# A change to a kernel

A Trainium2 kernel in Tile. Each change is traced through the code before it is run; then its result is given, and at the end why.

## The inputs

From the reference program:

~~~python
kernel_name = 'mk_conv_attn_hybrid_d4_conv_nhwc96_4543e3'
~~~

The reference program's inputs, by name, type and shape:

~~~text
x: float32 [4, 64, 64, 96]
L0_conv_in_proj_w: float32 [384, 96]
L0_conv_conv_w: float32 [192, 1, 3, 3]
L0_conv_conv_b: float32 [192]
L0_conv_x_proj_w: float32 [4, 38, 192]
L0_conv_dt_w: float32 [4, 192, 6]
L0_conv_dt_b: float32 [4, 192]
L0_conv_A_logs: float32 [768, 16]
L0_conv_Ds: float32 [768]
L0_conv_ln_w: float32 [192]
L0_conv_ln_b: float32 [192]
L0_conv_out_proj_w: float32 [96, 192]
L1_conv_in_proj_w: float32 [384, 96]
L1_conv_conv_w: float32 [192, 1, 3, 3]
L1_conv_conv_b: float32 [192]
L1_conv_x_proj_weight: float32 [4, 38, 192]
L1_conv_dt_projs_weight: float32 [4, 192, 6]
L1_conv_dt_projs_bias: float32 [4, 192]
L1_conv_A_logs: float32 [768, 16]
L1_conv_Ds: float32 [768]
L1_conv_ln_gamma: float32 [192]
L1_conv_ln_beta: float32 [192]
L1_conv_out_proj_w: float32 [96, 192]
L2_attn_Wqkv: float32 [96, 288]
L2_attn_bqkv: float32 [288]
L2_attn_Wff: float32 [96, 96]
L2_attn_bff: float32 [96]
L2_ffn_W1: float32 [384, 96]
L2_ffn_b1: float32 [384]
L2_ffn_W2: float32 [96, 384]
L2_ffn_b2: float32 [96]
L3_attn_Wqkv: float32 [96, 288]
L3_attn_bqkv: float32 [288]
L3_attn_Wff: float32 [96, 96]
L3_attn_bff: float32 [96]
L3_ffn_W1: float32 [384, 96]
L3_ffn_b1: float32 [384]
L3_ffn_W2: float32 [96, 384]
L3_ffn_b2: float32 [96]
~~~

## The kernel

This version passes the check below. Parts that the changes do not touch are left out, as marked.

~~~python
from contextlib import ExitStack
import concourse.bass as bass
import concourse.tile as tile
from concourse import mybir
from concourse.masks import make_identity
from concourse._compat import with_exitstack
F32 = mybir.dt.float32
F16 = mybir.dt.float16
BF16 = mybir.dt.bfloat16
F8 = mybir.dt.float8e5
AF = mybir.ActivationFunctionType
ALU = mybir.AluOpType
C = 96
D = 192
N = 16
R = 6
K = 4
HW = 64
L = HW * HW
T = 512
NT = L // T
TB = 1024
NTB = L // TB
J = 3
NG = 2
GN = N // NG
MANUAL = {mybir.EngineType.PE, mybir.EngineType.DVE, mybir.EngineType.Activation, mybir.EngineType.Pool}
POOL_N = (1, 4, 7, 10, 13)
@with_exitstack
def kernel_body(ctx: ExitStack, tc: tile.TileContext, ins, out, layers=(0, 1, 2, 3)):
    nc = tc.nc
    NB = out.shape[0]
    wp = ctx.enter_context(tc.tile_pool(name="wp", bufs=1))
    sp = ctx.enter_context(tc.tile_pool(name="sp", bufs=1))
    ps = ctx.enter_context(tc.tile_pool(name="ps", bufs=1, space=bass.MemoryType.PSUM))
    dr = ctx.enter_context(tc.tile_pool(name="dr", bufs=1, space=bass.MemoryType.DRAM))
    def st(shape, dtype, tag, bufs, name=None):
        return sp.tile(shape, dtype, tag=tag, name=name or tag, bufs=bufs)
    def psB():
        return ps.tile([128, TB], F32, tag="psB", name="psB", bufs=2)
    def psY():
        return ps.tile([128, TB], F32, tag="psY", name="psY", bufs=1)
    def psM(shape):
        return ps.tile(shape, F32, tag="psM", name="psM", bufs=2)
    def rep(shape, name):
        return st(shape, F32, "rep", 11, name)
    def flow(shape, name, dtype=F32):
        return st(shape, dtype, "flow", 6, name)
    def part(shape, name):
        return st(shape, F32, "part", 4, name)
    def wide(shape, name):
        return st(shape, F32, "wide", 4, name)
    def thin(shape, name):
        return st(shape, F32, "thin", 3, name)
    def small(shape, name, dtype=F32):
        return st(shape, dtype, name, 2, name)
    ident = wp.tile([128, 128], F32, tag="ident", name="ident")
    make_identity(nc, ident)
    mhalf = wp.tile([128, 32], F32, tag="mhalf", name="mhalf")
    nc.vector.memset(mhalf, -0.5)
    gmat = wp.tile([C, C], F32, tag="gmat", name="gmat")
    nc.sync.dma_start(gmat, ins["c_gmat"])
    hmask = wp.tile([C, C], F32, tag="hmask", name="hmask")
    nc.sync.dma_start(hmask, ins["c_hmask"])
# ... lines 65 to 68 left out
    sel = wp.tile([96, N, 128], BF16, tag="sel", name="sel")
# ... lines 70 to 75 left out
    ident8 = wp.tile([128, 128], F8, tag="ident8", name="ident8")
    nc.vector.tensor_copy(ident8, ident, saturate=False)
    fold = wp.tile([128, 64], F32, tag="fold", name="fold")
    nc.vector.tensor_add(fold, ident[:, 0:64], ident[:, 64:128])
    minus = wp.tile([96, 2 * N], BF16, tag="minus", name="minus")
    nc.vector.tensor_scalar_mul(minus, m32[0:96], -1.0)
    def per_channel(name, cols, src, tag):
        t = wp.tile([128, J, cols], F32, tag=tag, name=tag)
        for i in range(2):
            nc.sync.dma_start(t[64 * i : 64 * i + 64], src.rearrange("(j c) k -> c j k", c=64))
        return t
    def scan_weights(li):
        p = f"L{li}_"
        a = wp.tile([128, K, J, N // 2], F32, tag=p + "a", name=p + "a")
        for h in range(2):
            for k in range(K):
                for j in range(J):
                    nc.sync.dma_start(
                        a[64 * h : 64 * h + 64, k, j],
                        ins[p + "alog"][k].rearrange("(j c) (q h) -> h j c q", c=64, h=2)[h, j],
                    )
        nc.scalar.activation(a, a, AF.Exp)
        nc.vector.tensor_scalar_mul(a, a, -1.0)
        return {"a": a, "dtb": per_channel("dtb", K, ins[p + "dtb"], p + "dtb")}
    W = {li: scan_weights(li) for li in layers if li < 2}
    def conv_weights(li):
        p = f"L{li}_"
        w = {"cb": per_channel("cb", 1, ins[p + "cb"], p + "cb")}
        wf = w["wf"] = st([C, 9, D], F32, "wf", 1)
        nc.sync.dma_start(wf, ins[p + "cw"].partition_broadcast(C))
        wx = thin([C, D], "wx")
        nc.sync.dma_start(wx, ins[p + "win"][:, 0:D])
        nc.vector.tensor_mul(wf, wf, wx.unsqueeze(1).broadcast_to([C, 9, D]))
        wz = w["wz"] = st([C, D], F32, "wz", 1)
        nc.sync.dma_start(wz, ins[p + "win"][:, D:])
        return w
    def tail_weights(li):
        p = f"L{li}_"
        lnw, lnb, ds = (per_channel(n, m, ins[p + n], p + n) for n, m in (("lnw", 1), ("lnb", 1), ("ds", K)))
        ow = st([128, J, C], F32, "w1", 1, "ow")
        dsum = small([128, J, 1], "dsum")
        dg = st([128, J, 128], F32, "dg", 1)
        for i in range(2):
            nc.sync.dma_start(ow[64 * i : 64 * i + 64], ins[p + "ow"].rearrange("(j c) o -> c j o", c=64))
        nc.vector.reduce_sum(dsum, ds, axis=mybir.AxisListType.X)
        for j in range(J):
            nc.vector.tensor_scalar_mul(dg[:, j, :], ident, dsum[:, j, :])
        return {"ow": ow, "lnw": lnw, "lnb": lnb, "dg": dg}
    def mlp_weights():
        at = [li for li in layers if li >= 2]
        n = max(len(at), 1)
        w1 = st([C, n, 4 * C], F8, "wz", 1, "w1q")
        b1f = st([128, n, 3], F32, "b1f", 1)
        held = st([128, n * (6 * C + 1) + n * 3 * C // 4], F32, "wf", 1, "pj")
        pj = held[:, 0 : n * (6 * C + 1)].rearrange("p (n c) -> p n c", n=n)
        w2 = held[:, n * (6 * C + 1) :].bitcast(F8).rearrange("p (n m c) -> p n m c", n=n, m=3)
        def quantized(q, src, shape):
            t = wide(shape, "wq")
            nc.sync.dma_start(t, src)
            yield False
            yield False
            nc.vector.tensor_copy(q, t, saturate=False)
        for a, li in enumerate(at):
            p = f"L{li}_"
            nc.sync.dma_start(pj[0:C, a, 0 : 2 * C], ins[p + "wqkv"][:, C:])
            nc.sync.dma_start(pj[C : C + 1, a, 0 : 2 * C], ins[p + "bqkv"][:, C:])
            nc.sync.dma_start(pj[0 : C + 1, a, 2 * C : 3 * C + 1], ins[p + "wqt"])
            nc.sync.dma_start(pj[0:C, a, 3 * C + 1 : 4 * C + 1], ins[p + "wff"])
            nc.sync.dma_start(pj[C : C + 1, a, 4 * C + 1 : 5 * C + 1], ins[p + "bff"])
            yield from quantized(w1[:, a], ins[p + "w1"], [C, 4 * C])
            yield from quantized(w2[:, a], ins[p + "w2"].rearrange("(m p) c -> p m c", p=128), [128, 3, C])
            b1 = small([128, 3], "b1q", F8)
            yield from quantized(b1, ins[p + "b1"], [128, 3])
            nc.vector.tensor_copy(b1f[:, a], b1)
            b2 = small([128, C], "b2q", F8)
            yield from quantized(b2, ins[p + "b2"].partition_broadcast(128), [128, C])
            nc.vector.tensor_copy(pj[:, a, 5 * C + 1 :], b2)
            W[li] = {"pj": pj[0 : C + 1, a], "w1": w1[:, a], "w2": w2[:, a], "b1f": b1f[:, a],
                     "b2f": pj[:, a, 5 * C + 1 :]}
    MORE = 2
    eps = wp.tile([128, 1], F32, tag="eps", name="eps")
    nc.vector.memset(eps, 1e-5)
    def conv_pieces(w, xin, xc, zg, done):
        norms = []
        for i in range(2):
            stats = small([C, NT, 6], "gst")
            for t in range(NT):
                xb = thin([C, T], "xb")
                nc.sync.dma_start(xb, xin[i][:, t * T : (t + 1) * T])
                if t:
                    yield False
                nc.vector.bn_stats(stats[:, t, :], xb)
            mv = small([C, 2], "gmv")
            nc.vector.bn_aggr(mv, stats)
            yield False
# ... lines 171 to 188 left out
            shift = small([C, 1], f"gshift{i}")
            nc.vector.scalar_tensor_tensor(shift, mean, -1.0, scale, ALU.mult, ALU.mult)
            norms.append((scale, shift))
        rows = T // HW
        def load(t):
            pads = []
            for i in range(2):
                r0, r1 = t * rows - 1, (t + 1) * rows + 1
                lo, hi = max(r0, 0), min(r1, HW)
                pad = wide([C, rows + 2, HW + 2], "pad")
                nc.vector.memset(pad[:, :, 0:1], 0.0)
                nc.vector.memset(pad[:, :, HW + 1 : HW + 2], 0.0)
                if lo > r0:
                    nc.vector.memset(pad[:, 0, 1 : HW + 1], 0.0)
                if hi < r1:
                    nc.vector.memset(pad[:, rows + 1, 1 : HW + 1], 0.0)
                inner = pad[:, lo - r0 : hi - r0, 1 : HW + 1]
                nc.sync.dma_start(inner, xin[i][:, lo * HW : hi * HW].rearrange("p (r c) -> p r c", c=HW))
                pads.append((pad, inner))
            return pads
        coming = load(0)
# ... lines 210 to 239 left out
                if j == J - 1:
                    done[0] += 1
                yield False
    def tail_pieces(w, units, y, xc, zg, xin, xout, tokens, wide=wide, thin=thin, psM=psM):
        U = 256
        for t in units:
            while t * U >= flushed(y):
                yield False
            tt = slice(t * U, (t + 1) * U)
            yu, xu, yt, zu = (wide([128, J, U], n) for n in ("yu", "xu", "yt", "zu"))
            yt = yt.rearrange("p j (q c) -> p (j q c)", q=2).rearrange("p (q i j c) -> p q i j c", q=2, i=2, j=J)
            yn = yu.rearrange("p j c -> p (j c)").rearrange("p (q j i c) -> p q j i c", q=2, j=J, i=2)
            nc.sync.dma_start(yu, y[:, :, tt])
            nc.sync.dma_start(xu, xc[:, :, tt])
            nc.sync.dma_start(zu, zg[:, :, tt])
            xr = st([C, 2, U], F32, "xr", 1)
            for i in range(2):
                nc.sync.dma_start(xr[:, i, :], xin[i][:, tt])
            yield False
            yield False
            tot, nmean, dev = (small([128, 4], n) for n in ("ytot", "ynm", "ydev"))
            def statistics(q, pt):
                for i in range(2):
                    c = slice(2 * q + i, 2 * q + i + 1)
                    nc.scalar.activation(
                        yt[:, q, i], pt[:, i].rearrange("p (j c) -> p j c", j=J), AF.Copy, accum_out=tot[:, c]
                    )
                c = slice(2 * q, 2 * q + 2)
                nc.scalar.activation(nmean[:, c], tot[:, c], AF.Copy, scale=-1.0 / D)
                for i in range(2):
                    c = slice(2 * q + i, 2 * q + i + 1)
                    nc.scalar.activation(
                        pt[:, i], pt[:, i], AF.Square, bias=nmean[:, c], accum_out=dev[:, c]
                    )
            for q in range(2):
                tok = slice(q * 128, (q + 1) * 128)
                pt = psM([128, 2, D])
                for j in range(J):
                    o = pt[:, :, 64 * j : 64 * j + 64]
                    nc.tensor.matmul(o, yu[:, j, tok], ident, start=True, stop=False)
                    nc.tensor.matmul(o, xu[:, j, tok], w["dg"][:, j, :], start=False, stop=True)
                if q:
                    statistics(0, pts)
                pts = pt
# ... lines 284 to 292 left out
            yield False
            def normalize(q):
                for i in range(2):
                    c = 2 * q + i
                    nc.scalar.activation(
                        yn[:, q, :, i, :], yt[:, q, i], AF.Identity, bias=nb[:, c : c + 1], scale=rstd[:, c : c + 1]
                    )
            normalize(0)
            yield False
            for q in range(2):
                tok = slice(q * 128, (q + 1) * 128)
                at = slice(t * U + q * 128, t * U + (q + 1) * 128)
                pn = psM([128, J, 128])
                for j in range(J):
                    nc.tensor.transpose(pn[:, j, :], yn[:, q, j].rearrange("p i c -> p (i c)"), ident)
                yield True
                for j in range(J):
                    nc.scalar.activation(
                        pn[:, j, :], pn[:, j, :], AF.Identity, bias=w["lnb"][:, j, :], scale=w["lnw"][:, j, :]
                    )
                yield True
                yield True
                gt = thin([128, J, 128], "gt")
                nc.vector.tensor_mul(gt, pn, zu[:, :, tok])
                if q == 0:
                    normalize(1)
                yield True
                xo = thin([128, 2, C] if tokens else [C, 2, 128], "xn")
                pos = [None, None]
                for i in range(2):
                    half = slice(64 * i, 64 * i + 64)
                    po = pos[i] = psM([128, C] if tokens else [C, 128])
                    if tokens:
                        nc.tensor.matmul(po, xr[:, i, tok], ident[0:C, 0:C], start=True, stop=False)
                    else:
                        nc.tensor.matmul(po, ident[0:C, 0:C], xr[:, i, tok], start=True, stop=False)
                    for j in range(J):
                        g, o = gt[half, j, :], w["ow"][half, j, :]
                        g, o = (g, o) if tokens else (o, g)
                        nc.tensor.matmul(po, g, o, start=False, stop=(j == J - 1))
                yield True
                for i in range(2):
                    nc.scalar.copy(xo[:, i, :], pos[i])
                    nc.sync.dma_start(xout[i][at] if tokens else xout[i][:, at], xo[:, i, :])
            if tokens:
                ready[0] = t + 1
    def pieces(li, k, t):
        if li == 0:
            if k in (0, 2):
                tt = t if k == 0 else NTB - 1 - t
                img = lambda v: v[:, tt * TB : (tt + 1) * TB]
                view = lambda v: v if k == 0 else v[:, ::-1]
                return img, [(view, lambda o: o)], lambda py, v: [
                    (py[:, s * T : (s + 1) * T], view(v)[:, s * T : (s + 1) * T]) for s in range(2)
                ]
            cols = TB // HW
            tt = t if k == 1 else NTB - 1 - t
            img = lambda v: v.rearrange("p (h w) -> p h w", w=HW)[:, :, tt * cols : (tt + 1) * cols]
            def view(v):
                v = v.rearrange("p h w -> p w h")
                return v if k == 1 else v[:, ::-1, ::-1]
            return img, [(view, lambda o: o.rearrange("p (w h) -> p w h", h=HW))], lambda py, v: [
                (py[:, s * T : (s + 1) * T], view(v)[:, s * cols // 2 : (s + 1) * cols // 2]) for s in range(2)
            ]
        img = lambda v: v[:, t * TB : (t + 1) * TB]
        if k == 0:
            return img, [(lambda v: v, lambda o: o)], None
        s = 1 << k
        n = TB // (s * HW)
        def by_row(r):
            return (
                lambda v: v.rearrange("p (a i b j) -> p i a b j", i=s, j=s, b=HW // s)[:, r],
                lambda o: o.rearrange("p (a b i j) -> p i a b j", i=s, j=s, b=HW // s)[:, r],
            )
        def by_band(a):
            return (
                lambda v: v.rearrange("p (a i b j) -> p a b i j", i=s, j=s, b=HW // s)[:, a],
                lambda o: o.rearrange("p (a b i j) -> p a b i j", i=s, j=s, b=HW // s)[:, a],
            )
        def resumed(py, v):
            v = v.rearrange("p (a i b j) -> p a b i j", i=s, j=s, b=HW // s)
            return [(py[:, a * TB // n : (a + 1) * TB // n], v[:, a]) for a in range(n)]
        return img, [by_row(r) for r in range(s)] if s < n else [by_band(a) for a in range(n)], resumed
    def imaged(li, k, v):
        return v.rearrange("p (h w) -> p h w", h=HW) if li == 0 and k in (1, 3) else v
    def prepare(ph, k, t):
        li = phases[ph][0]
        img, views, resumed = pieces(li, k, t)
# ... lines 381 to 383 left out
        raws, pps, rests, pds = [], [], [], []
        taken = {}
        def weights():
            if t == 0:
                xp = st([128, J, 76], F32, "xp", 1)
                nc.sync.dma_start(xp, ins[f"L{li}_xp"][k])
                dtw = st([76, J, 128], F32, "dtw", 1)
                nc.sync.dma_start(dtw[64:76], ins[f"L{li}_dtw"][k])
                order[0] = (xp, dtw)
        def load(j):
            if k == 0:
                xs.append(st([128, TB], F32, "xs", 3))
                nc.sync.dma_start(xs[j], img(xcd[ph][:, j, :]))
                return
            r = imaged(li, k, st([128, TB], F32, "delta", 3, "xraw"))
            nc.sync.dma_start(r, img(xcd[ph][:, j, :]))
            raws.append(r)
        def permute(j):
            xs.append(st([128, TB], F32, "xs", 3))
            for src, dst in views:
                nc.scalar.copy(dst(xs[j]), src(raws[j]))
        def project(s, j):
            if j == 0:
                pps.append(psM([76, T]))
            nc.tensor.matmul(
                pps[s], order[0][0][:, j, :], xs[j][:, halves[s]], start=(j == 0), stop=(j == J - 1)
            )
        def rows(s):
            if s == 0:
                p["parts"] = st([96, TB], BF16, "spB", 2)
                p["bc"] = dr.tile([4 * N, TB], F32, tag="bc", name="bc", bufs=2)
# ... lines 415 to 417 left out
        def cut(s, q):
            of = taken.pop(s) if q else pps[s][0 : 2 * N]
            nc.scalar.copy(p["parts"][32 * q : 32 * q + 32, halves[s]], of)
        def take(s, q):
            of = taken[s] = psM([2 * N, T])
            part = slice(0, 32 * q + 32)
            nc.tensor.matmul(of, ident[0 : 2 * N, 0 : 2 * N], rests[s][0 : 2 * N], start=True, stop=False)
            nc.tensor.matmul(of, minus[part], p["parts"][part, halves[s]], start=False, stop=True)
        def steps(s, j):
            pds.append(psM([128, T]))
            nc.tensor.matmul(
                pds[-1], order[0][1][64:76, j, :], rests[s][64:76], start=True, stop=True
            )
        def biased(s, j):
            if s == 0:
                deltas.append(st([128, TB], F32, "delta", 3))
            nc.scalar.activation(
                deltas[j][:, halves[s]], pds[J * s + j], AF.Identity, bias=W[li]["dtb"][:, j, k : k + 1]
            )
        def softplus():
            for j in range(J):
                nc.scalar.activation(deltas[j], deltas[j], AF.Softplus)
        def inputs(j):
            nc.gpsimd.tensor_mul(xs[j], deltas[j], xs[j])
        def twice(key, j, i, h):
            if i == 0 and h == 0:
                p[key][j] = [st([128, TB], F32, "dup", 12, key[:-1]) for _ in range(2)]
            of = (deltas if key == "deltas" else xs)[j]
            nc.sync.dma_start(p[key][j][i][64 * h : 64 * h + 64], of[64 * i : 64 * i + 64])
        plan = {}
        def at(place, what, *arg):
            plan.setdefault(place, []).append((what, *arg))
# ... lines 450 to 483 left out
    def spread(task):
        _, at, v, n = task
        r = reps[at, v, n] = rep([128, TB], "crep" if v else "brep")
        row = 2 * N * v + N * (n % 2) + n - n % 2
        for h in range(2):
            nc.sync.dma_start(r[64 * h : 64 * h + 64], made[at]["bc"][row + h].partition_broadcast(64))
    def begin(i):
        at, g, j, n = tiles[i]
# ... lines 492 to 499 left out
        at, g, j, n = tiles[i]
# ... lines 501 to 506 left out
    def decays(i, out):
        at, g, j, n = tiles[i]
        ph, k, t = blocks[at]
        nc.scalar.activation(
            out, made[at]["deltas"][j][n % 2], AF.Exp, scale=W[phases[ph][0]]["a"][:, k, j, n // 2 : n // 2 + 1]
        )
    def product(i):
        at, g, j, n = tiles[i]
        if n not in POOL_N:
            nc.vector.tensor_mul(scanned[i][0], scanned[i][0], made[at]["dus"][j][n % 2])
    def scan(i):
        at, g, j, n = tiles[i]
# ... lines 519 to 529 left out
    def weigh(i):
        at, g, j, n = tiles[i]
        f = scanned[i][1]
        nc.gpsimd.tensor_mul(f[:, 0:TB], f[:, 1:], reps[at, 1, n])
    def recall(i):
        at, g, j, n = tiles[i]
        ph, k, t = blocks[at]
        if k:
            sums[at, j] = imaged(phases[ph][0], k, part([128, TB], "yold"))
            nc.sync.dma_start(sums[at, j], made[at]["img"](yd[ph][:, j, :]))
    def resume(i):
        at, g, j, n = tiles[i]
        py = sums[at, g, j] = psY()
        if g == 0 and blocks[at][1] == 0:
            return
        old = sums.pop((at, j))
        if g == 0:
            parts = made[at]["resumed"](py, old)
        else:
            parts = [(py[:, s * T : (s + 1) * T], old[:, s * T : (s + 1) * T]) for s in range(2)]
        banks = len(parts) * T // TB
        for m, (o, v) in enumerate(parts):
            nc.tensor.matmul(o, ident, v, start=(m % banks == 0), stop=False)
    def gather(i):
        at, g, j, n = tiles[i]
        py = sums[at, g, j]
        two = [scanned.pop(e)[1] for e in (i - 1, i)]
        fresh = g == 0 and blocks[at][1] == 0 and n == 1
        for s in range(2):
            ss = slice(s * T, (s + 1) * T)
            for e in range(2):
                nc.tensor.matmul(
                    py[64 * e : 64 * e + 64, ss], fold, two[e][:, ss],
                    start=fresh, stop=(n == g * GN + GN - 1),
                )
    def flush(i):
        at, g, j, n = tiles[i]
        ph, k, t = blocks[at]
        py = sums.pop((at, g, j))
        if g < NG - 1:
            sums[at, j] = part([128, TB], "ysum")
            nc.scalar.copy(sums[at, j], py)
            return
        yb = imaged(phases[ph][0], k, part([128, TB], "ynew"))
        for src, dst in made[at]["views"]:
            nc.scalar.copy(src(yb), dst(py))
        nc.sync.dma_start(made[at]["img"](yd[ph][:, j, :]), yb)
    Q = TB // 128
    class Step:
        def __init__(self, engine, us, take=(), give=(), wait=(), mark=None, forks=()):
            self.engine, self.us, self.take, self.give = engine, us, take, give
            self.wait, self.mark, self.forks = wait, mark, forks
    def run(threads, pools):
# ... lines 583 to 596 left out
        while state:
# ... lines 598 to 601 left out
                pools[tag].remove(got[-1])
                s[4][tag] = got[-1]
            got = [slot[1] for slot in got]
            s[0] = at + step.us + 0.15
            if step.engine:
                busy[step.engine] = at + step.us
            for tag in step.give:
# ... lines 609 to 614 left out
            except StopIteration:
                state.remove(s)
    def normed(xt, ones):
        held = yield Step("DVE", 3.1, take=("stats",))
        ts = held[:, 0 : 6 * Q].rearrange("p (q h s) -> p q h s", h=2, s=3)
        for q in range(Q):
            nc.vector.bn_stats(ts[:, q].rearrange("p h s -> p (h s)"), xt[:, q, :])
        dif, tot, dev, rs, rstd, nb = (held[:, m * Q : m * Q + Q] for m in range(6, 12))
        nc.vector.tensor_sub(dif, ts[:, :, 0, 1], ts[:, :, 1, 1])
        nc.vector.tensor_add(tot, ts[:, :, 0, 1], ts[:, :, 1, 1])
        nc.vector.tensor_add(dev, ts[:, :, 0, 2], ts[:, :, 1, 2])
        nc.vector.scalar_tensor_tensor(dif, dif, C / 4, dif, ALU.mult, ALU.mult)
        nc.vector.tensor_add(dev, dev, dif)
        nc.vector.tensor_scalar(rs, dev, 1.0 / C, 1e-5, ALU.mult, ALU.add)
        yield Step("POOL", 1.9)
        nc.gpsimd.tensor_tensor(rstd, rs, mhalf[:, 0:Q], ALU.pow)
        nc.gpsimd.tensor_mul(tot, tot, rstd)
        to = yield Step("ACT", 3.9, take=("tn",) if ones else ("quants",))
        tn = to if ones else to[:, 3, 0 : Q * C].rearrange("p (q c) -> p q c", c=C)
        if ones:
            nc.gpsimd.memset(tn[:, :, C : C + 1], 1.0)
        nc.scalar.activation(nb, tot, AF.Copy, scale=-0.5)
        for q in range(Q):
            nc.scalar.activation(
                tn[:, q, 0:C], xt[:, q, :], AF.Identity, bias=nb[:, q : q + 1], scale=rstd[:, q : q + 1],
                **({} if ones else {"saturate": False})
            )
        pn = yield Step("PE", 2.9 if ones else 1.2, take=("psB",), give=("stats",))
        pn = pn[0 : C + ones]
        for q in range(Q):
            nc.tensor.matmul(
                pn[:, q * 128 : (q + 1) * 128], tn[:, q, :], ident if ones else ident8, start=True, stop=True
            )
        return to, pn
    def gram(b, li, t, xt, pg):
        tn, pn = yield from normed(xt, 1)
        tT = yield Step("ACT", 1.0, take=("tT",), give=("psB",))
        nc.scalar.copy(tT, pn)
        yield Step("PE", 2.2, take=("G",), give=("tn",))
        for q in range(Q):
            nc.tensor.matmul(pg, tn[:, q, :], tn[:, q, :], start=(q == 0), stop=(q == Q - 1))
        yield Step("DVE", 0.3, give=("G",), mark=("gram", b, li, t))
        if (b, li) not in begun:
# ... lines 658 to 663 left out
        for li in ends:
# ... lines 665 to 667 left out
            def product(rows, lhsT, rhs):
                nc.tensor.matmul(pg[0:rows, 0:C], lhsT, rhs, start=True, stop=True)
                return pg[0:rows, 0:C]
# ... lines 671 to 688 left out
    def attended(b, li, xt, tT):
        tag, n = ("psB", Q) if b < NB - 2 else ("psM", Q // 2)
        yield Step(None, 0.0, wait=(("mm", b, li),))
        for a in range(0, Q, n):
            po = yield Step("PE", 0.28 * n, take=(tag,), give=("tT",) if a + n == Q else ())
            po = (po if n == Q else late(po)).rearrange("p (q c) -> p q c", c=128)
            for q in range(n):
                o = (a + q) * 128
                nc.tensor.matmul(po[:, q, 0:C], tT[:, o : o + 128], mixed[b], start=True, stop=True)
            yield Step("DVE", 1.0 if n == Q else 0.6, give=(tag,))
            nc.vector.tensor_add(xt[:, a : a + n, :], po[:, :, 0:C], xt[:, a : a + n, :])
    def feed_forward(key, w, xt):
        quants, pn = yield from normed(xt, 0)
        yield Step("DVE", 1.25, give=("psB",))
        tq, hq = quants[0:C, 0], quants[:, 1:]
        nc.vector.tensor_copy(tq, pn, saturate=False)
        def hidden(m):
            ph = yield Step("PE", 0.7, take=("psB",))
            for h in range(2):
                hh = slice(h * T, (h + 1) * T)
                nc.tensor.matmul(ph[:, hh], w["w1"][:, m * 128 : (m + 1) * 128], tq[:, hh], start=True, stop=True)
            h16 = yield Step("ACT", 1.0, take=("h16",), give=("psB",))
            nc.scalar.copy(h16, ph)
            yield Step("POOL", 1.2)
            nc.gpsimd.tensor_scalar(h16, h16, w["b1f"][:, m : m + 1], 0.0, ALU.add, ALU.max)
            yield Step("DVE", 0.75, give=("h16",), mark=("hq", *key, m))
            nc.vector.tensor_copy(hq[:, m, :], h16, saturate=False)
        def outer(h):
            tag = "O" if key[0] < NB - 2 else "psM"
            pz = yield Step("PE", 1.3, take=(tag,))
            pz = (pz if tag == "O" else late(pz)).rearrange("p (q c) -> p q c", c=128)
            for q in range(4):
                a = 4 * h + q
                for m in range(3):
                    nc.tensor.matmul(
                        pz[:, q, 0:C], hq[:, m, a * 128 : (a + 1) * 128], w["w2"][:, m, :],
                        start=(m == 0), stop=(m == 2),
                    )
            o16 = yield Step("ACT", 0.5, take=("o16",), give=(tag,), mark=("o", *key, h))
            nc.scalar.copy(o16, pz[:, :, 0:C])
            yield Step("POOL", 0.95)
            nc.gpsimd.tensor_add(o16, o16, w["b2f"].unsqueeze(1).broadcast_to([128, 4, C]))
            yield Step("DVE", 0.6, give=("o16",), mark=("x", *key, h))
            xb = xt[:, 4 * h : 4 * h + 4, :]
            nc.vector.tensor_add(xb, o16, xb)
        yield Step(None, 0.0, forks=[hidden(m) for m in range(3)])
        yield Step(None, 0.0, wait=[("hq", *key, m) for m in range(3)], forks=[outer(h) for h in range(2)])
        yield Step(None, 0.0, give=("quants",), wait=[("o", *key, h) for h in range(2)])
        yield Step(None, 0.0, wait=[("x", *key, h) for h in range(2)])
    def quarter(b, t, pg):
        fresh = [("tail", 4 * t + 3)] if b >= NB - 2 else []
        xt = yield Step(None, 4.0, take=("xt",), wait=fresh)
        nc.sync.dma_start(xt, xtd[b][t * TB : (t + 1) * TB].rearrange("(a p) c -> p a c", p=128))
        for m, li in enumerate(ends):
# ... lines 743 to 748 left out
        yield Step(None, 3.0, give=("xt",))
        nc.sync.dma_start(out[b, t * TB : (t + 1) * TB].rearrange("(a p) c -> p a c", p=128), xt)
    def late(m, banks={}):
        if m not in banks:
            banks[m] = psM([128, T])
        return banks[m]
# ... lines 755 to 757 left out
    pairs = NB // 2
    last = max(li for li in layers if li < 2)
    phases = [(li, pair) for li in (0, 1) if li in layers for pair in range(pairs)]
    xcd, zgd, yd = (
        [dr.tile([128, J, L], F32, tag=f"{n}{ph}", name=f"{n}{ph}") for ph in range(len(phases))]
        for n in ("xcd", "zgd", "yd")
    )
    xd = {(li, b): dr.tile([C, L], F32, tag=f"xd{li}{b}", name=f"xd{li}{b}") for li in (0, 1) for b in range(NB)}
    xtd = [dr.tile([L, C], F32, tag=f"xtd{b}", name=f"xtd{b}") for b in range(NB)]
    xof = {b: ins["x"][b] for b in range(NB)}
    xins = []
    for li, pair in phases:
        two = (2 * pair, 2 * pair + 1)
        xins.append([xof[b] for b in two])
        xof.update({b: xd[li, b] for b in two})
    done, ready = [[0] for _ in phases], [0]
    cw, tw = {}, {}
    def conv(ph):
        li = phases[ph][0]
        if li not in cw:
            cw[li] = conv_weights(li)
        yield from conv_pieces(cw[li], xins[ph], xcd[ph], zgd[ph], done[ph])
    def flushed(y):
        return L if y is not yd[-1] else max(0, (now[0] - 8) // per - (len(blocks) - NTB)) * TB
    def tail(ph, units=range(L // 256), **slots):
        li, pair = phases[ph]
        if li not in tw:
            tw[li] = tail_weights(li)
        yield from tail_pieces(
            tw[li], units, yd[ph], xcd[ph], zgd[ph], xins[ph],
            [xtd[2 * pair + i] if li == last else xd[li, 2 * pair + i] for i in range(2)], li == last, **slots
        )
    def behind(ph):
        if ph == 0:
            yield from convs[0]
        if ph + 1 < len(phases) and ph == 0:
            yield from conv(1)
        if ph > 0:
            yield from tail(ph - 1)
            if ph + 1 < len(phases):
                yield from conv(ph + 1)
        if ph + 1 == len(phases):
            yield from mlp_weights()
            yield from tail(ph, range(rest))
    blocks = [(ph, k, t) for ph in range(len(phases)) for k in range(K) for t in range(NTB)]
    tiles = [(at, g, j, n) for at in range(len(blocks)) for g in range(NG) for j in range(J)
             for n in range(g * GN, (g + 1) * GN)]
    per = NG * J * GN
    made, reps, sums, states, scanned, order = {}, {}, {}, {}, {}, [None]
    end = len(tiles)
    now, rest = [0], (L - TB) // 256
    with tc.manual_schedule(engines=MANUAL):
        convs = [conv(0)]
        while done[0][0] < TB // T:
            next(convs[0])
        made[0], plan, kept = prepare(*blocks[0])
        for place in sorted(plan):
            for what, *arg in plan[place]:
                what(*arg)
        aside, holds, todo = None, False, {}
        def advance():
            nonlocal aside, holds
            holds = next(aside, None) if aside is not None else None
            if holds is None:
                aside = None
# ... lines 823 to 885 left out
        bank = psY()
        pg = bank[0 : C + 1, 0 : C + 1]
        def several(n, shape, dtype, tag, bufs, name):
            return [st(shape, dtype, tag, bufs, name) for _ in range(n)]
# ... lines 890 to 913 left out
    for li, (xp, dtw, dtb, lnw, lnb) in names.items():
# ... lines 915 to 921 left out
        both = np.zeros((K, 128, J, 76), np.float32)
        back = np.zeros((K, 12, J, 128), np.float32)
# ... lines 924 to 936 left out
    for li in (2, 3):
# ... lines 938 to 954 left out
def build(a, layers=(0, 1, 2, 3)):
# ... lines 956 to 959 left out
    aps = {
        k: nc.dram_tensor(f"in_{k}", v.shape, mybir.dt.from_np(v.dtype), kind="ExternalInput").ap()
        for k, v in a.items()
    }
    out = nc.dram_tensor("out_0", (a["x"].shape[0], L, C), F32, kind="ExternalOutput").ap()
    with tile.TileContext(nc) as tc:
        kernel_body(tc, aps, out, layers=layers)
    return nc, arrays
def kernel(**inputs):
    from concourse.bass_utils import run_bass_kernel_spmd as run
    a = lay_out(inputs)
    nc, arrays = build(a)
    r = run(nc, [arrays], core_ids=[0])
    return r.results[0]["out_0"].reshape(a["x"].shape[0], HW, HW, C)
~~~

## The check

Each version is built for the chip and then run in the instruction-level simulator with its race detector on. The run must end, and the outputs must be finite and agree with the reference within bounds. A version can fail by a data race, a semaphore race, a deadlock, NaN or inf, wrong values, a read of memory that it has not written, or a refusal by the build. The simulator fills memory that was never written with NaN and refuses most reads of bytes that still belong to an earlier tile. Tile gives a tile its slot at its first write; tiles of one tag take their slots in the order in which the code first writes them, while other ready work may be reordered; a deadlock over slots is found when the kernel is built.

## Change 1, to the kernel above

~~~diff
--- before.py
+++ after.py
@@ -96,31 +96,33 @@
                     )
         nc.scalar.activation(a, a, AF.Exp)
         nc.vector.tensor_scalar_mul(a, a, -1.0)
-        return {"a": a, "dtb": per_channel("dtb", K, ins[p + "dtb"], p + "dtb")}
-    W = {li: scan_weights(li) for li in layers if li < 2}
+        return {"a": a, "dtb": per_channel("dtb", K, ins[p + "dtb"], p + "dtb"),
+                "ds": per_channel("ds", K, ins[p + "ds"], p + "ds")}
+    W = {}
     def conv_weights(li):
         p = f"L{li}_"
         w = {"cb": per_channel("cb", 1, ins[p + "cb"], p + "cb")}
         wf = w["wf"] = st([C, 9, D], F32, "wf", 1)
         nc.sync.dma_start(wf, ins[p + "cw"].partition_broadcast(C))
-        wx = thin([C, D], "wx")
+        wx = st([C, D], F32, "wx", 1)
         nc.sync.dma_start(wx, ins[p + "win"][:, 0:D])
-        nc.vector.tensor_mul(wf, wf, wx.unsqueeze(1).broadcast_to([C, 9, D]))
         wz = w["wz"] = st([C, D], F32, "wz", 1)
         nc.sync.dma_start(wz, ins[p + "win"][:, D:])
+        w["join"] = lambda: nc.vector.tensor_mul(wf, wf, wx.unsqueeze(1).broadcast_to([C, 9, D]))
         return w
+    def skips(li):
+        dsum = small([128, J, 1], "dsum")
+        nc.vector.reduce_sum(dsum, W[li]["ds"], axis=mybir.AxisListType.X)
+        dg = W[li]["dg"] = st([128, J, 128], F32, "dg", 1)
+        for j in range(J):
+            nc.scalar.activation(dg[:, j, :], ident, AF.Copy, scale=dsum[:, j, :])
     def tail_weights(li):
         p = f"L{li}_"
-        lnw, lnb, ds = (per_channel(n, m, ins[p + n], p + n) for n, m in (("lnw", 1), ("lnb", 1), ("ds", K)))
+        lnw, lnb = (per_channel(n, 1, ins[p + n], p + n) for n in ("lnw", "lnb"))
         ow = st([128, J, C], F32, "w1", 1, "ow")
-        dsum = small([128, J, 1], "dsum")
-        dg = st([128, J, 128], F32, "dg", 1)
         for i in range(2):
             nc.sync.dma_start(ow[64 * i : 64 * i + 64], ins[p + "ow"].rearrange("(j c) o -> c j o", c=64))
-        nc.vector.reduce_sum(dsum, ds, axis=mybir.AxisListType.X)
-        for j in range(J):
-            nc.vector.tensor_scalar_mul(dg[:, j, :], ident, dsum[:, j, :])
-        return {"ow": ow, "lnw": lnw, "lnb": lnb, "dg": dg}
+        return {"ow": ow, "lnw": lnw, "lnb": lnb}
     def mlp_weights():
         at = [li for li in layers if li >= 2]
         n = max(len(at), 1)
@@ -157,14 +159,21 @@
     nc.vector.memset(eps, 1e-5)
     def conv_pieces(w, xin, xc, zg, done):
         norms = []
+        def part_of(n):
+            xb = wide([C, T], "xb")
+            nc.sync.dma_start(xb, xin[n // NT][:, n % NT * T : (n % NT + 1) * T])
+            return xb
+        xbs = [part_of(n) for n in range(3)]
+        yield False
+        yield False
         for i in range(2):
             stats = small([C, NT, 6], "gst")
             for t in range(NT):
-                xb = thin([C, T], "xb")
-                nc.sync.dma_start(xb, xin[i][:, t * T : (t + 1) * T])
                 if t:
                     yield False
-                nc.vector.bn_stats(stats[:, t, :], xb)
+                nc.vector.bn_stats(stats[:, t, :], xbs.pop(0))
+                if i * NT + t + 3 < 2 * NT:
+                    xbs.append(part_of(i * NT + t + 3))
             mv = small([C, 2], "gmv")
             nc.vector.bn_aggr(mv, stats)
             yield False
@@ -189,6 +198,8 @@
             shift = small([C, 1], f"gshift{i}")
             nc.vector.scalar_tensor_tensor(shift, mean, -1.0, scale, ALU.mult, ALU.mult)
             norms.append((scale, shift))
+        if "join" in w:
+            w.pop("join")()
         rows = T // HW
         def load(t):
             pads = []
@@ -240,23 +251,30 @@
                 if j == J - 1:
                     done[0] += 1
                 yield False
-    def tail_pieces(w, units, y, xc, zg, xin, xout, tokens, wide=wide, thin=thin, psM=psM):
+    def tail_pieces(w, units, y, zg, xin, xout, tokens):
         U = 256
+        def load(t):
+            tt = slice(t * U, (t + 1) * U)
+            yu, zu = (wide([128, J, U], n) for n in ("yu", "zu"))
+            nc.sync.dma_start(yu, y[:, :, tt])
+            nc.sync.dma_start(zu, zg[:, :, tt])
+            return yu, zu
+        coming = None
         for t in units:
-            while t * U >= flushed(y):
+            tt = slice(t * U, (t + 1) * U)
+            if coming is None:
+                while t * U >= flushed(y):
+                    yield False
+                coming = load(t)
                 yield False
-            tt = slice(t * U, (t + 1) * U)
-            yu, xu, yt, zu = (wide([128, J, U], n) for n in ("yu", "xu", "yt", "zu"))
+                yield False
+            (yu, zu), coming = coming, None
+            yt = wide([128, J, U], "yt")
             yt = yt.rearrange("p j (q c) -> p (j q c)", q=2).rearrange("p (q i j c) -> p q i j c", q=2, i=2, j=J)
             yn = yu.rearrange("p j c -> p (j c)").rearrange("p (q j i c) -> p q j i c", q=2, j=J, i=2)
-            nc.sync.dma_start(yu, y[:, :, tt])
-            nc.sync.dma_start(xu, xc[:, :, tt])
-            nc.sync.dma_start(zu, zg[:, :, tt])
             xr = st([C, 2, U], F32, "xr", 1)
             for i in range(2):
                 nc.sync.dma_start(xr[:, i, :], xin[i][:, tt])
-            yield False
-            yield False
             tot, nmean, dev = (small([128, 4], n) for n in ("ytot", "ynm", "ydev"))
             def statistics(q, pt):
                 for i in range(2):
@@ -272,12 +290,11 @@
                         pt[:, i], pt[:, i], AF.Square, bias=nmean[:, c], accum_out=dev[:, c]
                     )
             for q in range(2):
-                tok = slice(q * 128, (q + 1) * 128)
                 pt = psM([128, 2, D])
                 for j in range(J):
-                    o = pt[:, :, 64 * j : 64 * j + 64]
-                    nc.tensor.matmul(o, yu[:, j, tok], ident, start=True, stop=False)
-                    nc.tensor.matmul(o, xu[:, j, tok], w["dg"][:, j, :], start=False, stop=True)
+                    nc.tensor.matmul(
+                        pt[:, :, 64 * j : 64 * j + 64], yu[:, j, q * 128 : (q + 1) * 128], ident, start=True, stop=True
+                    )
                 if q:
                     statistics(0, pts)
                 pts = pt
@@ -297,45 +314,66 @@
                     nc.scalar.activation(
                         yn[:, q, :, i, :], yt[:, q, i], AF.Identity, bias=nb[:, c : c + 1], scale=rstd[:, c : c + 1]
                     )
-            normalize(0)
-            yield False
-            for q in range(2):
-                tok = slice(q * 128, (q + 1) * 128)
-                at = slice(t * U + q * 128, t * U + (q + 1) * 128)
+            def back(q):
                 pn = psM([128, J, 128])
                 for j in range(J):
                     nc.tensor.transpose(pn[:, j, :], yn[:, q, j].rearrange("p i c -> p (i c)"), ident)
-                yield True
+                return pn
+            def scaled(pn):
                 for j in range(J):
                     nc.scalar.activation(
                         pn[:, j, :], pn[:, j, :], AF.Identity, bias=w["lnb"][:, j, :], scale=w["lnw"][:, j, :]
                     )
-                yield True
-                yield True
-                gt = thin([128, J, 128], "gt")
-                nc.vector.tensor_mul(gt, pn, zu[:, :, tok])
-                if q == 0:
-                    normalize(1)
-                yield True
-                xo = thin([128, 2, C] if tokens else [C, 2, 128], "xn")
-                pos = [None, None]
+            def gate(q, pn):
+                g = zu[:, :, q * 128 : (q + 1) * 128]
+                nc.vector.tensor_mul(g, pn, g)
+            normalize(0)
+            yield False
+            pn0 = back(0)
+            normalize(1)
+            yield True
+            scaled(pn0)
+            pn1 = back(1)
+            yield True
+            scaled(pn1)
+            yield True
+            gate(0, pn0)
+            n = units.index(t) + 1
+            if n < len(units) and units[n] * U < flushed(y):
+                coming = load(units[n])
+            yield True
+            gate(1, pn1)
+            yield True
+            if tokens:
+                po = psM([128, 2, 2, 128])
+                xo = thin([128, 2, 2, C], "xn")
                 for i in range(2):
                     half = slice(64 * i, 64 * i + 64)
-                    po = pos[i] = psM([128, C] if tokens else [C, 128])
-                    if tokens:
-                        nc.tensor.matmul(po, xr[:, i, tok], ident[0:C, 0:C], start=True, stop=False)
-                    else:
-                        nc.tensor.matmul(po, ident[0:C, 0:C], xr[:, i, tok], start=True, stop=False)
+                    for q in range(2):
+                        tok = slice(q * 128, (q + 1) * 128)
+                        o = po[:, i, q, 0:C]
+                        nc.tensor.matmul(o, xr[:, i, tok], ident[0:C, 0:C], start=True, stop=False)
+                        for j in range(J):
+                            nc.tensor.matmul(o, zu[half, j, tok], w["ow"][half, j, :], start=False, stop=(j == J - 1))
+                    yield True
+                nc.scalar.copy(xo, po[:, :, :, 0:C])
+                for i in range(2):
+                    nc.sync.dma_start(xout[i][tt].rearrange("(q p) c -> p q c", p=128), xo[:, i])
+                ready[0] = t + 1
+            else:
+                xo = thin([C, 2, U], "xn")
+                pos = []
+                for i in range(2):
+                    half = slice(64 * i, 64 * i + 64)
+                    pos.append(psM([C, U]))
+                    nc.tensor.matmul(pos[i], ident[0:C, 0:C], xr[:, i, :], start=True, stop=False)
                     for j in range(J):
-                        g, o = gt[half, j, :], w["ow"][half, j, :]
-                        g, o = (g, o) if tokens else (o, g)
-                        nc.tensor.matmul(po, g, o, start=False, stop=(j == J - 1))
-                yield True
+                        nc.tensor.matmul(pos[i], w["ow"][half, j, :], zu[half, j, :], start=False, stop=(j == J - 1))
+                    yield True
                 for i in range(2):
                     nc.scalar.copy(xo[:, i, :], pos[i])
-                    nc.sync.dma_start(xout[i][at] if tokens else xout[i][:, at], xo[:, i, :])
-            if tokens:
-                ready[0] = t + 1
+                    nc.sync.dma_start(xout[i][:, tt], xo[:, i, :])
+            yield False
     def pieces(li, k, t):
         if li == 0:
             if k in (0, 2):
@@ -384,6 +422,10 @@
         raws, pps, rests, pds = [], [], [], []
         taken = {}
         def weights():
+            if li not in W:
+                W[li] = scan_weights(li)
+            if t == 0 and k == 0 and "dg" not in W[li]:
+                skips(li)
             if t == 0:
                 xp = st([128, J, 76], F32, "xp", 1)
                 nc.sync.dma_start(xp, ins[f"L{li}_xp"][k])
@@ -534,33 +576,31 @@
     def recall(i):
         at, g, j, n = tiles[i]
         ph, k, t = blocks[at]
-        if k:
-            sums[at, j] = imaged(phases[ph][0], k, part([128, TB], "yold"))
-            nc.sync.dma_start(sums[at, j], made[at]["img"](yd[ph][:, j, :]))
+        sums[at, j] = imaged(phases[ph][0], k, part([128, TB], "yold"))
+        nc.sync.dma_start(sums[at, j], made[at]["img"]((yd if k else xcd)[ph][:, j, :]))
     def resume(i):
         at, g, j, n = tiles[i]
+        ph, k, t = blocks[at]
         py = sums[at, g, j] = psY()
-        if g == 0 and blocks[at][1] == 0:
-            return
         old = sums.pop((at, j))
-        if g == 0:
+        of = W[phases[ph][0]]["dg"][:, j, :] if g == 0 and k == 0 else ident
+        if g == 0 and k:
             parts = made[at]["resumed"](py, old)
         else:
             parts = [(py[:, s * T : (s + 1) * T], old[:, s * T : (s + 1) * T]) for s in range(2)]
         banks = len(parts) * T // TB
         for m, (o, v) in enumerate(parts):
-            nc.tensor.matmul(o, ident, v, start=(m % banks == 0), stop=False)
+            nc.tensor.matmul(o, of, v, start=(m % banks == 0), stop=False)
     def gather(i):
         at, g, j, n = tiles[i]
         py = sums[at, g, j]
         two = [scanned.pop(e)[1] for e in (i - 1, i)]
-        fresh = g == 0 and blocks[at][1] == 0 and n == 1
         for s in range(2):
             ss = slice(s * T, (s + 1) * T)
             for e in range(2):
                 nc.tensor.matmul(
                     py[64 * e : 64 * e + 64, ss], fold, two[e][:, ss],
-                    start=fresh, stop=(n == g * GN + GN - 1),
+                    start=False, stop=(n == g * GN + GN - 1),
                 )
     def flush(i):
         at, g, j, n = tiles[i]
@@ -602,7 +642,7 @@
                 pools[tag].remove(got[-1])
                 s[4][tag] = got[-1]
             got = [slot[1] for slot in got]
-            s[0] = at + step.us + 0.15
+            s[0] = at + step.us + (0.4 if step.engine == "PE" else 0.15)
             if step.engine:
                 busy[step.engine] = at + step.us
             for tag in step.give:
@@ -639,7 +679,7 @@
                 tn[:, q, 0:C], xt[:, q, :], AF.Identity, bias=nb[:, q : q + 1], scale=rstd[:, q : q + 1],
                 **({} if ones else {"saturate": False})
             )
-        pn = yield Step("PE", 2.9 if ones else 1.2, take=("psB",), give=("stats",))
+        pn = yield Step("PE", 1.5 if ones else 1.0, take=("psB",), give=("stats",))
         pn = pn[0 : C + ones]
         for q in range(Q):
             nc.tensor.matmul(
@@ -650,7 +690,7 @@
         tn, pn = yield from normed(xt, 1)
         tT = yield Step("ACT", 1.0, take=("tT",), give=("psB",))
         nc.scalar.copy(tT, pn)
-        yield Step("PE", 2.2, take=("G",), give=("tn",))
+        yield Step("PE", 1.1, take=("G",), give=("tn",))
         for q in range(Q):
             nc.tensor.matmul(pg, tn[:, q, :], tn[:, q, :], start=(q == 0), stop=(q == Q - 1))
         yield Step("DVE", 0.3, give=("G",), mark=("gram", b, li, t))
@@ -690,12 +730,12 @@
         tag, n = ("psB", Q) if b < NB - 2 else ("psM", Q // 2)
         yield Step(None, 0.0, wait=(("mm", b, li),))
         for a in range(0, Q, n):
-            po = yield Step("PE", 0.28 * n, take=(tag,), give=("tT",) if a + n == Q else ())
+            po = yield Step("PE", 0.18 * n, take=(tag,), give=("tT",) if a + n == Q else ())
             po = (po if n == Q else late(po)).rearrange("p (q c) -> p q c", c=128)
             for q in range(n):
                 o = (a + q) * 128
                 nc.tensor.matmul(po[:, q, 0:C], tT[:, o : o + 128], mixed[b], start=True, stop=True)
-            yield Step("DVE", 1.0 if n == Q else 0.6, give=(tag,))
+            yield Step("DVE", 1.0 if n == Q else 0.65, give=(tag,))
             nc.vector.tensor_add(xt[:, a : a + n, :], po[:, :, 0:C], xt[:, a : a + n, :])
     def feed_forward(key, w, xt):
         quants, pn = yield from normed(xt, 0)
@@ -709,13 +749,13 @@
                 nc.tensor.matmul(ph[:, hh], w["w1"][:, m * 128 : (m + 1) * 128], tq[:, hh], start=True, stop=True)
             h16 = yield Step("ACT", 1.0, take=("h16",), give=("psB",))
             nc.scalar.copy(h16, ph)
-            yield Step("POOL", 1.2)
-            nc.gpsimd.tensor_scalar(h16, h16, w["b1f"][:, m : m + 1], 0.0, ALU.add, ALU.max)
-            yield Step("DVE", 0.75, give=("h16",), mark=("hq", *key, m))
+            yield Step("DVE", 0.6)
+            nc.vector.tensor_scalar(h16, h16, w["b1f"][:, m : m + 1], 0.0, ALU.add, ALU.max)
+            yield Step("DVE", 0.9, give=("h16",), mark=("hq", *key, m))
             nc.vector.tensor_copy(hq[:, m, :], h16, saturate=False)
         def outer(h):
             tag = "O" if key[0] < NB - 2 else "psM"
-            pz = yield Step("PE", 1.3, take=(tag,))
+            pz = yield Step("PE", 1.0, take=(tag,))
             pz = (pz if tag == "O" else late(pz)).rearrange("p (q c) -> p q c", c=128)
             for q in range(4):
                 a = 4 * h + q
@@ -728,7 +768,7 @@
             nc.scalar.copy(o16, pz[:, :, 0:C])
             yield Step("POOL", 0.95)
             nc.gpsimd.tensor_add(o16, o16, w["b2f"].unsqueeze(1).broadcast_to([128, 4, C]))
-            yield Step("DVE", 0.6, give=("o16",), mark=("x", *key, h))
+            yield Step("DVE", 0.65, give=("o16",), mark=("x", *key, h))
             xb = xt[:, 4 * h : 4 * h + 4, :]
             nc.vector.tensor_add(xb, o16, xb)
         yield Step(None, 0.0, forks=[hidden(m) for m in range(3)])
@@ -779,13 +819,13 @@
         yield from conv_pieces(cw[li], xins[ph], xcd[ph], zgd[ph], done[ph])
     def flushed(y):
         return L if y is not yd[-1] else max(0, (now[0] - 8) // per - (len(blocks) - NTB)) * TB
-    def tail(ph, units=range(L // 256), **slots):
+    def tail(ph, units=range(L // 256)):
         li, pair = phases[ph]
         if li not in tw:
             tw[li] = tail_weights(li)
         yield from tail_pieces(
-            tw[li], units, yd[ph], xcd[ph], zgd[ph], xins[ph],
-            [xtd[2 * pair + i] if li == last else xd[li, 2 * pair + i] for i in range(2)], li == last, **slots
+            tw[li], units, yd[ph], zgd[ph], xins[ph],
+            [xtd[2 * pair + i] if li == last else xd[li, 2 * pair + i] for i in range(2)], li == last
         )
     def behind(ph):
         if ph == 0:
@@ -811,6 +851,8 @@
         while done[0][0] < TB // T:
             next(convs[0])
         made[0], plan, kept = prepare(*blocks[0])
+        if len(phases) > pairs:
+            W[phases[-1][0]] = scan_weights(phases[-1][0])
         for place in sorted(plan):
             for what, *arg in plan[place]:
                 what(*arg)
~~~

### Trace

1. Hunks in order.
- `scan_weights` also loads `ds`; `W` starts empty.
- `conv_weights`: `wx` gets its own tag (1 slot); the `wf` multiply is deferred as `join`.
- New `skips`: `dsum`, `dg` (tag "dg", 1 slot), written by ScalarE with a pointer scale.
- `tail_weights` loses `ds` and `dg`.
- `conv_pieces`: `xb` moves to "wide" (4 slots), three ahead; `join` is called before `load`.
- `tail_pieces`: `yu`, `zu` prefetched; `xu` gone; the gate is written into `zu`; new `po` [128,2,2,128]; `pos` [96,256].
- `weights`: fills `W[li]`, calls `skips`.
- `recall`, `resume`, `gather`: k=0 seeds psY with `dg` times `xcd`; `gather` never starts a group.
- Step times change; bias and relu on `h16` move to VectorE.
- `tail` drops `slots`; the last layer's scan weights are preloaded.

2. `W`. Is `W[li]` there before it is read? `prepare(*blocks[0])` returns before the plan runs, and the printed readers `biased`, `decays`, `resume` are deferred calls. `weights` fills `W[0]` when the plan runs; `W[1]` is set by `W[phases[-1][0]] = scan_weights(...)` once, so the tags `L1_a`, `L1_ds` get one tile each. Where the plan places `weights` is left out. It must precede `project`, which needs `order[0]`, and `project` feeds `steps` and `biased`, so `dtb` exists in time.

3. "dg" slot. `skips(1)` runs inside `weights` for block (first phase of layer 1, k=0, t=0), prepared during layer 0's last block, k=3. The readers of layer 0's `dg` are `resume` calls with `g == 0 and k == 0`, all issued in the k=0 blocks of that phase. They precede the new write in program order, so the single slot is free. `dsum` is written by `reduce_sum` and read as `scale=dsum[:, j, :]`, a [128,1] fp32 SBUF pointer, which ScalarE accepts.

4. Statistics ring. `part_of(0..2)` takes 3 of 4 "wide" slots. Trip n reads tile n, then loads n+3 while n+3 < 16: trip 0 loads 3, trip 8 loads 11 (`xin[1]`, columns 1536:2048), trip 12 loads 15, trips 13 to 15 load nothing. `xbs` ends empty and at most 3 tiles are unread. `join` follows the statistics and precedes `load(0)`, so the convolution matmuls read the multiplied `wf`; the second pair finds `join` popped and does not multiply twice.

5. Seed in `resume`. For k=0, g=0: `old` is [128,1024] from `xcd`, `imaged` leaves it flat, parts are two of 512 columns, `banks` = 2·512//1024 = 1, so both matmuls have `start=True` on all 128 partitions, one bank each. With `of` diagonal, py[p, c] = dsum[p, j]·xc[p, c]. For k=0 both layers' view is the identity (`view = lambda v: v if k == 0`, and `lambda v: v`), so the token order matches the scan. `gather` then adds with `start=False` onto set bits. The term reaches `yd` once, via `flush`, and replaces the removed `xu` matmul: the same sum. The call site of `recall` is left out.

6. Tail "wide" count. Unit t holds `yu`, `zu`, `yt`: 3 slots. The prefetch after `gate(0, pn0)` asks two more: the new `yu` takes the fourth slot, the new `zu` needs a release. `yt`'s last reader is `normalize(1)` and `yu`'s is `back(1)`, both issued earlier, so a slot frees without needing later work. Next unit: `yt` needs a slot while new `yu`, new `zu` and possibly old `zu` are held: 3, one free. No cycle.

7. `yn` aliasing `yu`. `normalize(0)` overwrites bytes of `yu` after the `pt` matmuls of both q have read it, on the same tile, which Tile tracks. `gate` reads PSUM `pn` and SBUF `g` and writes `g` exactly in place: one PSUM input, legal. `pn0` and `pn1` hold both psM slots until `gate(0)` and `gate(1)`, under `yield True`; the allocation of `po` or `pos[0]` comes after both gates.

8. Non-token output. `pos[i]` is [96,256] fp32, 1024 bytes, its own tile and bank. Seed with K=96, then three matmuls with `w["ow"][half, j, :]` and `zu[half, j, :]`, both starting at partition 64·i. `pos[0]` takes rows 0:64, `pos[1]` rows 64:128, in separate tiles as before the change. Shapes: out [96,256], `xo[:, i, :]` [96,256], `xout[i][:, tt]` [96,256].

9. Token output, taken when `li == last`, which is layer 1. `po` is 2·2·128·4 = 2048 bytes, one bank, 128 partitions. Groups lie at columns 0, 128, 256, 384, each 96 wide. Does a later `start=True` spoil an earlier group? It clears bits over the bank, not data, and each group is finished with `stop=(j == J - 1)` before the next opens. The Trainium skill, "PSUM — Partial Sum Buffer", states matmuls start and complete in program order. Values hold. `nc.scalar.copy(xo, po[:, :, :, 0:C])` reads only written columns.

10. Row tiles in that bank. For i=0 the matmuls use `zu[0:64]`, `ow[0:64]`: PE rows 0:64. For i=1 they use `zu[64:128]`, `ow[64:128]`: rows 64:128, a different row tile. Before the change `po = pos[i] = psM(...)` gave each half its own bank; now both halves write `po`, on all four quadrants. The PE sequence is: (0,0) seed, three low-row matmuls; (0,1) seed, three low; (1,0) seed, three high; (1,1) seed, three high. The same skill page quotes the vendor that different row tiles may not access one bank together and software must synchronise them, and records an error or wrong sums when they do.

11. What stands between the last low-row matmul and the first high-row one? Only the (1,0) seed on rows 0:96 and whatever PE work `yield True` lets in. The seed overlaps both row ranges, so on the array it may separate them in practice; the Trainium skill does not say that an intervening matmul counts as synchronisation. No other engine touches `po` between the halves: the only read is the copy after both. Tile gives two TensorE instructions queue order only, so no semaphore lies between the rows 0:64 writes and the rows 64:128 writes. The access pair is unordered beyond issue order, in every token unit.

12. The rest. `nc.vector.tensor_scalar(h16, h16, b1f..., add, max)` is followed on VectorE by the copy to `hq`, a read-after-write on one tile that Tile guards. Changed Step times reorder the steps in the partly left-out `run`. `tail` no longer accepts slot arguments; its later caller is left out. SBUF grows by `wx`, 768 bytes, and `xn` at 2048 bytes if "thin" was smaller; no total can be formed. The DMA `xo[:, i]` [128,2,96] matches `(q p) c -> p q c`.

13. Weighing. Steps 2 to 9 and 12 close on printed lines. The open item is steps 10 and 11: two row tiles now share the single-bank `po` with no semaphore, in every unit of layer 1's tail. The seed matmul between them is the reason it may be tolerated. The forecast is a PSUM bank conflict reported at the first token-mode tail, with a pass as the next most likely result.

Verdict before the run: it fails with a data race (chance of passing: 36 in 100).

### Result

The version failed with a data race.

~~~text
PsumBankConflict: PSUM bank conflict (core 0): PE WRITE(psM_39953) and the earlier PE WRITE(psM_39953) both use PSUM bank 0, partitions 0-31, and nothing orders them: the earlier instruction is PE instruction #15476 and engine PE is only synchronized with PE instructions through #15452. PSUM collision: two Tensor Engine matmuls from different row tiles (stationary operands at SBUF partitions 0 and 64, tiling mode 64x128) write the same PSUM bank quadrant (partitions 0-127 and 0-127) without ordering. The PE array runs different row tiles of one tiling mode concurrently; on trn2 this is NRT error 1004 (PSUM_COLLISION) at 4 or more fp32 columns per matmul and silently wrong sums at 1-2 columns.
Prior Instruction I-39962 :  PE Matmult out=[dt.float32@psM_39953_set+128:[[512, 128], [1, 96]]] in=[dt.float32@ow_39734_set+192:[[288, 64], [1, 96]], dt.float32@zu_39738_set+640:[[768, 64], [1, 128]]] start_tensor_calc=False stop_tensor_calc=True tile_size=(64, 128) tile_position=(0, 0) 
Current Instruction I-39964 :  PE Matmult out=[dt.float32@psM_39953_set+256:[[512, 128], [1, 96]]] in=[dt.float32@ow_39734_set+18432:[[288, 64], [1, 96]], dt.float32@zu_39738_set+49152:[[768, 64], [1, 128]]] start_tensor_calc=False stop_tensor_calc=False tile_size=(64, 128) tile_position=(64, 0) 
~~~

## Trying a fix

Steps 10 and 11 found it: I-39962 is the last low-row matmul (`po[:, 0, 1]`, offset 128), I-39964 the first high-row one (`po[:, 1, 0]`, offset 256), both in `psM_39953`. For the checker, the seed between them does not order them. Each `i` needs its own PSUM tile.

~~~diff
--- before.py
+++ after.py
@@ -346,17 +346,18 @@
             yield True
             if tokens:
-                po = psM([128, 2, 2, 128])
+                pos = []
                 xo = thin([128, 2, 2, C], "xn")
                 for i in range(2):
+                    pos.append(psM([128, 2, 128]))
                     half = slice(64 * i, 64 * i + 64)
                     for q in range(2):
                         tok = slice(q * 128, (q + 1) * 128)
-                        o = po[:, i, q, 0:C]
+                        o = pos[i][:, q, 0:C]
                         nc.tensor.matmul(o, xr[:, i, tok], ident[0:C, 0:C], start=True, stop=False)
                         for j in range(J):
                             nc.tensor.matmul(o, zu[half, j, tok], w["ow"][half, j, :], start=False, stop=(j == J - 1))
                     yield True
-                nc.scalar.copy(xo, po[:, :, :, 0:C])
                 for i in range(2):
+                    nc.scalar.copy(xo[:, i], pos[i][:, :, 0:C])
                     nc.sync.dma_start(xout[i][tt].rearrange("(q p) c -> p q c", p=128), xo[:, i])
                 ready[0] = t + 1
~~~

Each half now writes its own bank, and within a bank the two groups use one row range and follow each other. Two psM tiles are held at once, which `pn0` and `pn1` already do and the non-token branch does too, so no new slot peak arises. The yield between the halves now comes with one tile held. The main risk is a second fault later in the last tail or the left-out ending; a pass is more likely. Chance of passing: 82 in 100.

The patched version passed the check.

The pass confirms that the halves no longer share a bank, though the patched version was not run on a chip. It cures the fault and gives up the joint tile and its single ScalarE copy. The forecast's "the two groups use one row range" is false: each seed reads `xr[:, i, tok]` on rows 0:96.

## Why change 1 failed

The deciding rule comes from the Trainium skill, "PSUM — Partial Sum Buffer": different row tiles may not access one bank at the same time, and software must synchronise them. Disjoint columns do not help. Before the change, `po = pos[i] = psM(...)` protected these lines with one tile, and so one bank, per half.

On a chip, an overlap at 96 columns gives error 1004 by that page; whether the seed separates the two writes there is not run.

The trace in hindsight. The forecast was right. Steps 10 and 11 decided it. Step 12's 2048 bytes for `xn` is right for the [96,2,256] form (the token form [128,2,2,96] takes 1536 bytes per partition), but its condition does not hold: "thin" already held `xb` at 2048 before the change, so it does not grow. The result settles step 11's doubt for the checker: the intervening seed is not ordering. Steps 2, 3 and 5 rested on left-out lines (the placing of `weights` and `recall`). Step 3 is too narrow where it puts the readers of layer 0's `dg` in one phase: `phases` has a phase of layer 0 for each pair, and the k=0 blocks of each read it. All of them still come before the phases of layer 1. The patched version passed, so this check found no second fault behind the first.

To carry over. When a change merges PSUM output tiles into one bank, list the row tile of each writing matmul: the start partition of its operands and its tiling mode. If two of one tiling mode start at different partitions (0 and 64 here, mode 64x128) and their outputs share a 32-partition quadrant of the bank, program order on TensorE does not separate them. Give each row tile its own PSUM tile, or order the writes with a semaphore.
